# A change to a kernel

A Trainium2 kernel in raw Bass. Each change is traced through the code before it is run; then its result is given, and at the end why.

## The inputs

The reference program's inputs, by name, type and shape:

~~~text
x: float32 [2, 1024, 256]
ctx_1024: float32 [2, 77, 256]
mask_Bx1x1xS2_ik0: int32 [2, 1, 1, 77]
mask_1x1xSxS2_ik0: int32 [1, 1, 1024, 77]
L0_xattn_Wq1: float32 [16, 256, 16]
L0_xattn_Wk1: float32 [16, 256, 16]
L0_xattn_Wv1: float32 [16, 256, 16]
L0_xattn_bv1: float32 [16, 16]
L0_xattn_Wq2: float32 [16, 256, 16]
L0_xattn_Wk2: float32 [16, 256, 16]
L0_xattn_Wv2: float32 [16, 256, 16]
L0_xattn_bv2: float32 [16, 16]
L0_xattn_g1: float32 [256]
L0_xattn_be1: float32 [256]
L0_xattn_g2: float32 [256]
L0_xattn_be2: float32 [256]
L0_xattn_g3: float32 [256]
L0_xattn_be3: float32 [256]
L0_xattn_Wf1: float32 [256, 1024]
L0_xattn_bf1: float32 [1024]
L0_xattn_Wf2: float32 [1024, 256]
L0_xattn_bf2: float32 [256]
L0_ffn_W: float32 [256, 256]
L0_ffn_b: float32 [256]
L0_ffn_lora_down: float32 [4, 100]
L0_ffn_lora_up: float32 [50, 4]
L0_ffn_down_aux: float32 [100, 256]
L0_ffn_up_aux: float32 [256, 50]
L1_xattn_Wq: float32 [256, 256]
L1_xattn_bq: float32 [256]
L1_xattn_Wk: float32 [256, 256]
L1_xattn_bk: float32 [256]
L1_xattn_Wv: float32 [256, 256]
L1_xattn_bv: float32 [256]
L1_ffn_ln1_w: float32 [256]
L1_ffn_ln1_b: float32 [256]
L1_ffn_ln2_w: float32 [256]
L1_ffn_ln2_b: float32 [256]
L1_ffn_smha_sim: float32 [256, 8]
L1_ffn_smha_gates: float32 [8]
L1_ffn_q_proj: float32 [8, 256, 128]
L1_ffn_k_proj: float32 [8, 256, 128]
L1_ffn_v_proj: float32 [8, 256, 128]
L1_ffn_o_proj: float32 [8, 128, 256]
L1_ffn_moe_sim: float32 [256, 8]
L1_ffn_moe_gates: float32 [8]
L1_ffn_w1: float32 [8, 256, 256]
L1_ffn_w2: float32 [8, 256, 256]
~~~

## The kernel

This version passes the check below. Parts that the changes do not touch are left out, as marked.

~~~python
from contextlib import ExitStack
import concourse.bass as bass
from concourse import mybir
F32 = mybir.dt.float32
F32R = mybir.dt.float32r
BF16 = mybir.dt.bfloat16
I32 = mybir.dt.int32
ALU = mybir.AluOpType
ACT = mybir.ActivationFunctionType
AX = mybir.AxisListType
P = 128
B, S, D, T = 2, 1024, 256, 77
N = B * S
TILES = N // P
TPB = S // P
HEADS, HD = 16, 16
KC = D // P
FF = 1024
FCH = FF // P
EXPERTS = 8
HA = 128
# ... lines 22 to 25 left out
GROUPS = B * HEADS // GRP
# ... lines 27 to 32 left out
HH = HEADS // 2
PIECES = [(lo, min(P, HH * T - lo)) for lo in range(0, HH * T, P)]
PIECE_HEADS = [(lo // T, (lo + rows - 1) // T + 1) for lo, rows in PIECES]
BCAST = ["bv1", "bv2", "g1", "be1", "g2", "be2", "g3", "be3", "bf2", "lb", "bv3",
         "n1w", "n1b", "n2w", "n2b"]
STEPS = [(tt, c) for tt in range(TPB) for c in range(2) if tt < 4 * (c + 1)]
MIXED = [0, 7, 6, 1, 2, 5, 4, 3]
LEAD, NEGAT, PVAT, STEPC, MAXC, OUTAT = 16, 12, 2, 600, 1000, 5
PROJ_STEPS = 8 + 1 + TPB // 2
def norm_order():
# ... lines 43 to 54 stand in the diff
    for k in range(4):
        yield "n2", k
NORMS = list(norm_order())
def attention_plan():
    for n in range(GROUPS + 1):
# ... lines 60 to 64 left out
        for u in range(units):
            if n > 0:
                tt, c = STEPS[u // GRP]
                yield "score", n - 1, tt, c, u % GRP
            if u == 1 and n > 1:
                yield "evac", n - 2
            if u == OUTAT and n > 1:
                yield "out", n - 2
            if u == 20 and n in (5, 6):
                yield "norm", n - 5
            if u == 20 and n in (6, 7):
                yield "turn", n - 6
            if n == 0:
                for m in ((2 * u, 2 * u + 1) if u < len(maxima) // 2 else ()):
                    yield ("max", n) + maxima[m]
                    done += 1
                if u < PROJ_STEPS:
                    yield "project", n, u
            while done < len(maxima) and (sum(maxima_work[:done + 1]) * sum(steps_work[:-LEAD])
                                          <= sum(steps_work[:u + 1]) * sum(maxima_work)):
                yield ("max", n) + maxima[done]
                done += 1
            if u == units - NEGAT and n < GROUPS:
                assert done == len(maxima)
                yield "neg", n
            if n > 0 and u % GRP == PVAT and u > GRP:
                yield ("pv", n - 1) + STEPS[u // GRP - 1]
        if n > 0:
            yield ("pv", n - 1) + STEPS[-1]
    yield "evac", GROUPS - 1
    yield "out", GROUPS - 1
def build(nc, a, out, stop=None):
    ctx = ExitStack()
    with ctx:
        def sb(name, shape, dt):
            return ctx.enter_context(nc.sbuf_tensor(name, shape, dt))
        def sem(name):
            return ctx.enter_context(nc.semaphore(name))
        X = sb("X", [P, TILES, D], F32)
# ... lines 104 to 109 stand in the diff
        ARENA = sb("ARENA", [P, 31696], F32)
        TRR = nc.alloc_sbuf_tensor_at("TRR", [P, KC, N], F32R, offset=tr_at)
        PS = ctx.enter_context(nc.psum_tensor("PS", [P, 8, 512], F32))
        def bc(name):
            return BC[:, BCAST.index(name), :]
        def region(lo, n, pattern=None, parts=P, **kw):
            v = ARENA[0:parts, lo:lo + n]
            return v.rearrange(pattern, **kw) if pattern else v
        def part(name, lo, n, pattern, **kw):
            return nc.alloc_sbuf_tensor_at(name, [P, n], F32R, offset=arena_at + 4 * lo)[:, :].rearrange(pattern, **kw)
        def w6(n):
            return W6[:, n * KC * D:(n + 1) * KC * D].rearrange("p (k f) -> p k f", k=KC)
# ... lines 122 to 133 left out
        tmp = sb("tmp", [P, 2, D], F32)
        ctxT = sb("ctxT", [P, KC, B * T], F32)
        bf1c = sb("bf1c", [P, FCH], F32)
# ... lines 137 to 153 left out
        PARTS = [region(12288 + 1536 * s, 1536).bitcast(BF16).rearrange("p (c s) -> p c s", c=3)
# ... lines 155 to 161 left out
        mrest = region(30128, P, parts=GRP * TPB)
        mparts = region(30256, 3 * P, parts=GRP * TPB).bitcast(BF16).rearrange("p (u c s) -> p u c s", u=2, c=3)
        negm = region(30640, 2 * GRP * TPB, "p (u m) -> p u m", u=2)
        rsum = region(30704, GRP * TPB)
        QT = region(0, 4096, "p (g s) -> p g s", g=2)
        KBD = region(4096, B * 2 * 8 * T, "p (b g h t) -> p b g h t", b=B, g=2, h=8)
        VBD = region(6560, 4 * 5 * HH * VW, "p (b g j h e) -> p b g j h e", b=B, g=2, j=len(PIECES), h=HH)
        EX = [region(9280 + HH * T * s, HH * T, "p (h t) -> p h t", h=HH) for s in range(4)]
        PTS = [region(11744 + 640 * s, 640, "p (j s) -> p j s", s=P) for s in range(4)]
        KTX = region(29136, 2 * B * T, "p (g t) -> p g t", g=2)
# ... lines 172 to 184 stand in the diff
        LD2 = region(21504, 256, parts=50)
        UPT = region(21760, 256, parts=50)
        LDT = region(22016, 4, parts=100)
        LUT = region(22020, 50, parts=4)
        WQKV = region(15312, 6144, "p (k e f) -> p k e f", k=KC, e=EXPERTS)
        WQKVP = [part(f"WQKVP{w}", lo, 6144, "p (k e f) -> p k e f", k=KC, e=EXPERTS) for w, lo in enumerate((21456, 15312))]
        WO = region(27600, 2048, "p (e f) -> p e f", e=EXPERTS)
        W1 = region(15312, 4096, "p (k e f) -> p k e f", k=KC, e=EXPERTS)
        W1P = [part(f"W1P{w}", lo, 4096, "p (k e f) -> p k e f", k=KC, e=EXPERTS) for w, lo in enumerate((19408, 15312))]
        W2 = region(23504, 4096, "p (e k f) -> p e k f", e=EXPERTS, k=KC)
        W2P = [part(f"W2P{w}", lo, 4096, "p (e k f) -> p e k f", e=EXPERTS, k=KC) for w, lo in enumerate((0, 23504))]
        TRP = [[TRR[:, :, :], part(f"TRL{n}", lo, 4096, "p (k s) -> p k s", k=KC)] for n, lo in enumerate((0, 10240))]
# ... lines 197 to 202 left out
        PT1 = W6[:, 2048:3072].rearrange("p (t s) -> p t s", t=TPB)
        ATT = BC[:, 6:10, :].rearrange("p n f -> p (n f)").rearrange("p (e f) -> p e f", e=EXPERTS)
        ATTT = TR[:, :, N - 4 * P:N]
        RANK = tmp[:, :, :].rearrange("p u (i e j) -> p u i e j", i=4, e=EXPERTS)
        LG = region(14848, 8 * 4 * EXPERTS, "p (u n) -> p u n", u=8)
        INT = [part(f"INT{s}", (4096, 6144, 8192, 27600)[s], 2048, "p (w c s) -> p w c s", w=2, c=KC) for s in range(4)]
        INTF = [region(29648 + 512 * s, 512) for s in range(4)]
        scratch = nc.dram_tensor("qk_parts", [B, 2, D, 3, S], BF16, kind="Internal").ap()
# ... lines 211 to 216 left out
        ln_ready = sem("ln_ready")
# ... lines 218 to 238 left out
        ss_ready = sem("ss_ready")
        ssr_ready = sem("ssr_ready")
        gate_in = sem("gate_in")
        gate_exp = sem("gate_exp")
# ... lines 243 to 248 stand in the diff
        w1_split = sem("w1_split")
        w2_split = sem("w2_split")
        sims_split = sem("sims_split")
        int_ready = sem("int_ready")
        stored = sem("stored")
        loads = {"wq1": 1, "wk1": 1, "wv1": 1, "ctx": 1, "bc": 1, "wq2": 1, "wk2": 1, "wv2": 1, "bf1": 1, "bq3": 1,
                 "bk3": 1, "sims": 2, "gates": 2, "wf1": 1, "wf2": 1, "wt": 1, "lora": 4, "w1": 1, "w2": 1,
                 "wq3": 1, "wk3": 1, "wv3": 1, "wqkv": 1, "wo": 1, "masks": 2}
# ... lines 257 to 259 left out
        def loaded(eng, name):
            eng.wait_ge(load_sem[name], 16 * loads[name])
        last_use = {}
        uses = {}
        full_count = [0] * 8
        free_count = [0] * 8
        def claim(key, banks, readers=1, signals=1):
# ... lines 267 to 277 left out
            uses[key] = (banks[0], full_count[banks[0]], free_count[banks[0]])
        def filled(ins, key):
            ins.then_inc(bank_full[uses[key][0]], 1)
        def arrived(eng, key):
            eng.wait_ge(bank_full[uses[key][0]], uses[key][1])
        def released(ins, key):
            ins.then_inc(bank_free[uses[key][0]], 1)
        def drained(eng, key):
            eng.wait_ge(bank_free[uses[key][0]], uses[key][2])
        def ln_count(name, i):
            return 4 * NORMS.index((name, i // 4)) + i % 4 + 1
        def chunk_at(u, first, every):
            c, rest = divmod(u - first, every)
            return c if rest == 0 and 0 <= c < 4 else None
        block = ctx.enter_context(nc.Block())
        @block.tensor
# ... lines 294 to 301 stand in the diff
            def turn(name, norm, src, c, banks=(0, 1)):
                for i in range(4 * c, 4 * c + 4):
                    bank = banks[i % 2]
                    claim((name, i), [bank])
                    pe.wait_ge(ln_ready, ln_count(norm, i))
                    for k in range(KC):
                        ins = nc.tensor.transpose(PS[:, bank, P * k:P * k + P], src[:, i, P * k:P * k + P], ident[:, :])
                    filled(ins, (name, i))
            def turned(name, c):
                for i in range(4 * c, 4 * c + 4):
                    drained(pe, (name, i))
            def qk_transposes(i):
# ... lines 314 to 317 left out
                filled(ins, ("qk1", i))
            pe.wait_ge(consts, 1)
            def project(b, step):
                banks = ((2, 3, 4, 5, 6, 7), (6, 7, 4, 5))[b]
                if step == 0:
                    for c in (2 * b, 2 * b + 1):
                        turn("t_in", "in", H, c, ((0, 1), (4, 5))[b])
                    for c in (2 * b, 2 * b + 1):
                        turned("t_in", c)
                if step < 8:
                    g, w, c = step // 4, step // 2 % 2, step % 2
                    loaded(pe, ("wq1", "wk1")[w])
# ... lines 330 to 332 left out
                    for k in range(KC):
                        ins = mm(PS[:, bank, :], w6(w)[:, k, P * g:P * g + P],
                                 TR[:, k, S * b + 512 * c:S * b + 512 * c + 512], start=k == 0, stop=k == KC - 1)
                    filled(ins, key)
                elif step > 8:
                    loaded(pe, "wv1")
                    for m in (2 * step - 18, 2 * step - 17):
                        i = TPB * b + m
                        bank = banks[(8 + m) % len(banks)]
                        claim(("v1", i), [bank])
                        for k in range(KC):
                            ins = mm(PS[:, bank, 0:D], TR[:, k, P * i:P * i + P], w6(2)[:, k, :], start=k == 0, stop=k == KC - 1)
                        filled(ins, ("v1", i))
# ... lines 346 to 355 left out
            def queries(layer, wq, c):
                loaded(pe, wq[1])
                for g in range(2):
                    key = ("q", layer, c, g)
                    claim(key, [4 + g])
                    for k in range(KC):
                        ins = mm(PS[:, 4 + g, :], wq[0][:, k, P * g:P * g + P],
                                 TR[:, k, 512 * c:512 * c + 512], start=k == 0, stop=k == KC - 1)
                    filled(ins, key)
            def gate_input(n, u, first, every):
                for m in range(4):
                    c = chunk_at(u, first + m, every)
                    if c is not None:
# ... lines 369 to 372 left out
                        pe.wait_ge(ln_ready, ln_count(("n1", "n2")[n], i))
# ... lines 374 to 397 left out
            for op, n, *at in attention_plan():
# ... lines 399 to 401 left out
                elif op == "max":
# ... lines 403 to 406 left out
                    for c in range(st // 4 + 1):
                        cols = min(512, P * (st + 1) - 512 * c)
# ... lines 409 to 422 left out
                elif op == "score":
# ... lines 424 to 426 left out
                    lo = max(P * tt, 512 * c)
# ... lines 428 to 437 left out
                elif op == "pv":
# ... lines 439 to 443 left out
                    lo = max(P * tt, 512 * c)
# ... lines 445 to 451 left out
                elif op == "turn":
                    pe.wait_ge(ln_ready, ln_count("g1", 4 * n + 3))
# ... lines 454 to 488 left out
            def cross(layer):
                pe.wait_ge(kv_ready, 2 * B * (layer + 1))
# ... lines 491 to 498 left out
                def context_values():
                    wv = W3[:, 1, :, :] if layer else w6(5)
                    loaded(pe, "wv3" if layer else "wv2")
                    for b in range(B):
                        pe.wait_ge(crep_ready, B * layer + b + 1)
                        crep = CREP[layer][b].rearrange("p k h t -> p k (h t)")
                        for j, (lo, rows) in enumerate(PIECES):
# ... lines 506 to 509 left out
                            for k in range(KC):
                                ins = mm(PS[0:rows, bank, 0:2 * HD * (h1 - h0)].rearrange("p (g f) -> p g f", g=2), crep[:, k, lo:lo + rows],
                                         wv[:, k, :].rearrange("p (g f) -> p g f", g=2)[:, :, HD * h0:HD * h1],
                                         start=k == 0, stop=k == KC - 1)
                            filled(ins, key)
                def turn_probs(u):
                    pe.wait_ge(ex_ready, UNITS * layer + u + 1)
                    ex = EX[u % 4].rearrange("p h t -> p (h t)")
                    for m in range(2):
                        claim(("px", layer, u, m), [4 + m])
                        for j, (lo, rows) in list(enumerate(PIECES))[4 * m:4 * m + 4]:
                            col = P * (j % 4)
                            ins = nc.tensor.transpose(PS[0:rows, 4 + m, col:col + P], ex[:, lo:lo + rows], ident[:, :])
                        filled(ins, ("px", layer, u, m))
                def values(u):
# ... lines 525 to 527 left out
                    if u == 0:
                        pe.wait_ge(vx_ready, B * len(PIECES) * (layer + 1))
                    drained(pe, ("px", layer, u, 0))
                    drained(pe, ("px", layer, u, 1))
                    for j, (lo, rows) in enumerate(PIECES):
                        ins = mm(PS[:, 6 + t % 2, VW * HH * g:VW * HH * (g + 1)], PTS[u % 4][0:rows, j, :],
                                 VBD[0:rows, t // TPB, g, j, :, :], start=j == 0, stop=j == len(PIECES) - 1)
                    if g == 1:
                        filled(ins, ("ox", layer, t))
                for u in range(-2, UNITS + 1):
                    if layer == 0 and (u + 2) % 8 == 0 and 0 < u + 2 < UNITS:
                        c = (u + 2) // 8
                        if c >= 2:
                            turn("t_g1", "g1", H, c)
                            turned("t_g1", c)
                        queries(0, (w6(3), "wq2"), c)
# ... lines 544 to 549 left out
                    if u >= 1:
                        values(u - 1)
                    if layer == 0:
                        low_rank(u)
# ... lines 554 to 596 stand in the diff
            for i in range(TILES):
                if i in (1, 2):
                    for u in range(39, 43) if i == 1 else (43,):
                        gate_input(0, u, 15, 8)
                for e in range(EXPERTS):
# ... lines 602 to 606 left out
                    filled(mm3(PS[:, bank, 0:3 * HA], lambda w, k: TRP[0][w][:, k, P * i:P * i + P],
# ... lines 608 to 611 left out
            loaded(pe, "wo")
            def row_scores(i):
                b, st = i // TPB, i % TPB
                drained(pe, ("qk1", i))
                claim(("s1", i), [0, 1])
                for c in range(st // 4 + 1):
                    cols = min(512, P * (st + 1) - 512 * c)
                    diag = c == st // 4
                    ins = mm(PS[:, c, 0:cols], QK1[:, 0, P * i:P * i + P],
                             QK1[:, 1, S * b + 512 * c:S * b + 512 * c + cols], stop=not diag)
                    if diag:
                        ins = mm(PS[:, c, cols - P:cols], identb[:, :], maskq[:, :], start=False)
                filled(ins, ("s1", i))
            row_scores(0)
            for i in range(TILES + 2):
                if i + 1 < TILES:
                    row_scores(i + 1)
                if 0 < i <= TILES:
# ... lines 630 to 634 left out
                    filled(ins, ("at", t))
                if i < TILES:
                    drained(pe, ("s1", i))
                    claim(("p1", i), [2, 3])
                    for tt in range(i % TPB + 1):
                        ins = nc.tensor.transpose(PS[:, 2 + tt // 4, P * (tt % 4):P * (tt % 4) + P],
                                                  P1[i % 2][:, P * tt:P * tt + P], ident[:, :])
                    filled(ins, ("p1", i))
# ... lines 643 to 682 left out
        def _(sp):
            def wload(name, dst, key, pattern="(k p) f -> p k f", **kw):
                load(sp, name, dst, a[key].rearrange(pattern, **kw))
            xd = a["x"].rearrange("(i p) d -> p i d", p=P)
            for k in range(4):
                sp.dma_start(X[:, 4 * k:4 * k + 4, :], xd[:, 4 * k:4 * k + 4, :]).then_inc(x_in[k], 16)
                if k == 0:
                    wload("wq1", w6(0), "wq1", p=P)
                    wload("wk1", w6(1), "wk1", p=P)
            load(sp, "ctx", ctxT[:, :, :], a["ctxT"].rearrange("(k p) t -> p k t", p=P))
            wload("wv1", w6(2), "wv1", p=P)
            load(sp, "bc", BC[:, :, :], a["bcast"].rearrange("(o n) d -> o n d", o=1).broadcast_to([P, len(BCAST), D]))
            for n, name in enumerate(("wq2", "wk2", "wv2")):
                wload(name, w6(3 + n), name, p=P)
            load(sp, "bf1", bf1c[:, :], a["bf1"])
            load(sp, "bq3", bq3c[:, :], a["bq3"])
            load(sp, "bk3", bk3c[:, :], a["bk3"])
            for n, name in enumerate(("sim1", "sim2")):
                load(sp, "sims", sims[:, n, :, :], a[name].rearrange("(k p) e -> p k e", p=P))
            for n, name in enumerate(("gates1", "gates2")):
                load(sp, "gates", gates[:, n, :],
                     a[name].rearrange("(o e) -> o e", o=1).broadcast_to([P, EXPERTS]))
            def load_pack(n):
                b, h0 = n // 4, GRP * (n % 4)
                for w, packs, order in ((0, PACKQ, QPART), (1, PACKK, KPART)):
                    src = scratch[b, w].rearrange("(h e) c s -> c e h s", h=HEADS)
                    for r, part in enumerate(order):
                        sp.dma_start(packs[n % SLOTS][HD * r:HD * r + HD, :, :],
                                     src[part, :, h0:h0 + GRP, :]).then_inc(pack_in[n % SLOTS], 16)
# ... lines 712 to 723 left out
            for n in range(GROUPS):
# ... lines 725 to 728 left out
                if 1 <= n < GROUPS - 2:
                    arrived(sp, ("score", n - 1, TPB - 1, 1, GRP - 1))
                    load_pack(n + 2)
            sp.wait_ge(sa_used, 4)
            load(sp, "lora", DAUX, a["daux"])
            load(sp, "lora", UPT, a["upT"])
            load(sp, "lora", LDT, a["ldT"])
# ... lines 736 to 747 stand in the diff
            drained(sp, ("lin", TILES - 1))
            arrived(sp, ("vx", 1, B - 1, len(PIECES) - 1))
            sp.wait_ge(kv_ready, 2 * B * 2)
            load(sp, "wqkv", WQKV, a["wqkv"].rearrange("(k p) e f -> p k e f", p=P))
            wload("wo", WO, "wo", "e p f -> p e f")
# ... lines 753 to 756 left out
            for c in range(8):
                for m in (2 * c % 4, 2 * c % 4 + 1):
                    drained(sp, ("m2", EXPERTS * (c // 2) + EXPERTS - 1, m))
                sp.dma_start(od[:, 2 * c:2 * c + 2, :], X[:, 2 * c:2 * c + 2, :]).then_inc(stored, 16)
            sp.wait_ge(stored, 16 * 8)
        @block.scalar
        def _(act):
            def evacuate(name, c):
                for i in range(4 * c, 4 * c + 4):
                    arrived(act, (name, i))
                    released(nc.scalar.copy(TR[:, :, P * i:P * i + P],
                                            PS[:, uses[(name, i)][0], 0:D].rearrange("p (k s) -> p k s", k=KC)), (name, i))
            def gate_input(n, u, first, every):
                for m in range(4):
                    c = chunk_at(u, first + m, every)
                    if c is not None:
# ... lines 773 to 777 left out
                        src = PS[:, uses[key][0], 0:D].rearrange("p (k s) -> p k s", k=KC)
                        nc.scalar.copy(TRP[n][0][:, :, P * i:P * i + P], src)
                        released(nc.scalar.copy(TRF[:, m], src), key)
                c = chunk_at(u, first, every)
                if c is not None:
                    for i in range(4 * c, 4 * c + 4):
                        act.wait_ge(ln_ready, ln_count(("n1", "n2")[n], i))
# ... lines 785 to 792 left out
            def project(b, step):
# ... lines 794 to 796 left out
                if step < 8:
# ... lines 798 to 802 left out
                    nc.scalar.copy(PARTS[u // 2 % 4][:, 0, 512 * (u % 2):512 * (u % 2) + 512],
                                   PS[:, uses[key][0], :]).then_inc(hi_ready, 1)
# ... lines 805 to 841 left out
            def context(layer):
                for g in range(2):
# ... lines 844 to 846 left out
                    else:
                        ins = nc.scalar.activation(KTX[:, g, :], PS[:, 4 + g, 0:B * T], ACT.Identity, bias=bk3c[:, g:g + 1])
                    released(ins, ("kx", layer, g))
            def queries(layer, c):
                for g in range(2):
                    key = ("q", layer, c, g)
                    arrived(act, key)
                    src, dst = PS[:, 4 + g, :], QT[:, g, 512 * c:512 * c + 512]
                    if layer == 0:
                        ins = nc.scalar.copy(dst, src)
                    else:
                        ins = nc.scalar.activation(dst, src, ACT.Identity, bias=bq3c[:, g:g + 1])
                    released(ins, key)
            def cross(layer):
                for u in range(-2, UNITS + 1):
# ... lines 862 to 869 left out
                    if layer and 4 <= u < 4 + 3 * EXPERTS and (u - 4) % 3 == 0:
                        e = (u - 4) // 3
                        loaded(act, "wqkv")
                        nc.scalar.copy(WQKVP[0][:, :, e, :], WQKV[:, :, e, :]).then_inc(wqkv_upper, 1)
                    if u >= 1:
                        if u >= 5:
                            arrived(act, ("ox", layer, (u - 5) // 2))
                        for m in range(2):
                            key = ("px", layer, u - 1, m)
                            arrived(act, key)
                            rows, cols = ((P, 4), (PIECES[4][1], 1))[m]
                            released(nc.scalar.copy(PTS[(u - 1) % 4][0:rows, 4 * m:4 * m + cols, :],
                                                    PS[0:rows, 4 + m, 0:P * cols].rearrange("p (j s) -> p j s", s=P)), key)
                    if layer == 0 and (u + 2) % 8 == 0 and 0 < u + 2 < UNITS:
                        if u + 2 >= 16:
                            evacuate("t_g1", (u + 2) // 8)
                        queries(0, (u + 2) // 8)
                    if layer:
                        gate_input(0, u - 1, 15, 8)
            context(0)
            queries(0, 0)
            cross(0)
# ... lines 892 to 913 stand in the diff
                gate_input(0, u, 15, 8)
            for i in range(TILES):
                arrived(act, ("qk1", i))
                ins = nc.scalar.copy(QK1[:, :, P * i:P * i + P], PS[:, 2 + i % 2, 0:2 * P].rearrange("p (w s) -> p w s", w=2))
                released(ins, ("qk1", i))
            def row_probs(i):
                cols = P * (i % TPB + 1)
# ... lines 921 to 923 left out
                ins = nc.scalar.activation(P1[i % 2][:, 0:cols], PS[:, 0:2, :].rearrange("p b s -> p (b s)")[:, 0:cols], ACT.Exp,
                                           bias=l1s[:, i % 2, 0:1], scale=HA ** -0.5, accum_out=l1s[:, i % 2, 1:2])
                released(ins, ("s1", i))
            row_probs(0)
            for i in range(TILES + 2):
                gate_input(1, i - 1, 8, 4)
                gate_exponentials(1, i, 8, 4)
                if i < TILES:
# ... lines 932 to 934 left out
                    cols = P * (i % TPB + 1)
                    released(nc.scalar.copy(PT1.rearrange("p t s -> p (t s)")[:, 0:cols],
                                            PS[:, 2:4, :].rearrange("p b s -> p (b s)")[:, 0:cols]), ("p1", i))
                if i + 1 < TILES:
                    row_probs(i + 1)
                if 0 < i <= TILES:
# ... lines 941 to 944 left out
                    released(nc.scalar.copy(ATTT, PS[:, 5:7, :]), ("at", t))
# ... lines 946 to 949 left out
            for n in range(4 * EXPERTS):
                if n >= 4:
                    arrived(act, ("m2", n - 4, 3))
                for ic in range(2):
# ... lines 954 to 957 left out
                    src = PS[:, uses[key][0], :]
# ... lines 959 to 961 left out
        def _(dve):
# ... lines 963 to 971 left out
            def layernorm(src, dst, tiles, scale=None, shift=None):
                statistics(src, tiles)
                if scale:
                    center(src, dst, tiles, scale)
                    divide_by_spread(dst, tiles, shift)
                else:
                    norms[0] += 1
                    dve.wait_ge(rstd_ready, norms[0])
                    for i in tiles:
                        v.tensor_scalar(dst[:, i, :], src[:, i, :], mv[:, i, 0:1], rstd[:, i:i + 1],
                                        ALU.subtract, ALU.mult).then_inc(ln_ready, 1)
# ... lines 983 to 996 left out
            def divide_by_spread(dst, tiles, shift):
                norms[0] += 1
                dve.wait_ge(rstd_ready, norms[0])
                for i in tiles:
                    v.scalar_tensor_tensor(out=tile_of(dst, i), in0=tile_of(dst, i), scalar=rstd[:, i:i + 1], in1=bc(shift),
                                           op0=ALU.mult, op1=ALU.add).then_inc(ln_ready, 1)
            batches = [list(range(4 * k, 4 * k + 4)) for k in range(4)]
# ... lines 1004 to 1007 left out
            def project(b, step):
# ... lines 1009 to 1016 left out
                if 0 < step < 9:
                    t = 8 * b + step - 1
                    part = PARTS[t // 2 % 4]
                    dve.wait_ge(mid_ready, t + 1)
                    drained(dve, ("qk", b, (step - 1) // 4, (step - 1) // 2 % 2, (step - 1) % 2))
                    v.tensor_tensor(part[:, 2, 512 * (t % 2):512 * (t % 2) + 512], REST[t % 3],
                                    part[:, 1, 512 * (t % 2):512 * (t % 2) + 512], ALU.subtract).then_inc(parts_ready, 1)
# ... lines 1024 to 1047 left out
            def context_values(layer):
                bias = bc(("bv2", "bv3")[layer]).rearrange("p (g h e) -> p g h e", g=2, h=HH)
# ... lines 1050 to 1058 left out
                for j in (len(PIECES) - 2, len(PIECES) - 1):
                    drained(dve, ("vx", layer, B - 1, j))
                for b in range(B):
                    for j, (lo, rows) in enumerate(PIECES):
                        h0, h1 = PIECE_HEADS[j]
                        part = VBD[0:rows, b, :, j, h0:h1, :]
                        v.tensor_tensor(part[:, :, :, 0:HD], part[:, :, :, 0:HD],
                                        part[:, :, :, HD:VW].broadcast_to([rows, 2, h1 - h0, HD]), ALU.mult).then_inc(vx_ready, 1)
            loaded(dve, "sims")
            v.tensor_tensor(simsq[:, :, :, :], sims[:, :, :, :], sims[:, :, :, :], ALU.mult).then_inc(sim_ready, 1)
            def unit_columns():
# ... lines 1070 to 1076 left out
                v.tensor_tensor(simparts[:, 1], sims[:, :, :, :], simparts[:, 0].bitcast(F32), ALU.subtract).then_inc(sims_split, 1)
# ... lines 1078 to 1086 left out
            for op, n, *at in attention_plan():
# ... lines 1088 to 1098 left out
                elif op == "neg":
# ... lines 1100 to 1109 left out
                    v.tensor_tensor(mparts[:, n % 2, 2, :], mrest, mparts[:, n % 2, 1, :],
                                    ALU.subtract).then_inc(mparts_ready, 1)
# ... lines 1112 to 1148 left out
            def gate_input(n, u, first, every):
                c = chunk_at(u, first + 4, every)
                if c is not None:
                    for m in range(4):
                        i = 4 * c + m
                        drained(dve, (("t_n1", "t_n2")[n], i))
                        v.tensor_tensor(TRP[n][1][:, :, P * i:P * i + P], TRF[:, m],
                                        TRP[n][0][:, :, P * i:P * i + P].bitcast(F32), ALU.subtract).then_inc(lower_ready, 1)
# ... lines 1157 to 1162 left out
            def gate(n, c):
# ... lines 1164 to 1185 left out
                v.tensor_tensor(l[4], l[1], s[0].unsqueeze(2).broadcast_to(per), ALU.subtract).then_inc(gate_in, 1)
# ... lines 1187 to 1202 left out
            def cross(layer):
                x = X if layer else H
                def shift(u):
# ... lines 1206 to 1213 left out
                    if layer:
# ... lines 1215 to 1221 left out
                        v.tensor_reduce(most, ex, AX.X, ALU.max).then_inc(most_ready, 1)
# ... lines 1223 to 1226 left out
                def divide(t):
# ... lines 1228 to 1233 left out
                    released(ins, key)
                    drained(dve, key)
                    link(v.tensor_tensor(x[:, t, :], x[:, t, :], tmp[:, t % 2, :], ALU.add))
                    if t % 4 == 3:
                        if layer:
                            statistics(x, batches[t // 4])
                        else:
                            layernorm(x, H, batches[t // 4], "g2", "be2")
                for u in range(UNITS + 3 if layer == 0 else 39):
# ... lines 1243 to 1254 left out
                    else:
                        c = chunk_at(u, 11, 8)
                        if c is not None:
                            norms[0] += 1
                            dve.wait_ge(rstd_ready, norms[0])
                            for i in batches[c]:
                                v.tensor_scalar(H[:, i, :], X[:, i, :], mv[:, i, 0:1], rstd[:, i:i + 1],
                                                ALU.subtract, ALU.mult).then_inc(ln_ready, 1)
                            dve.wait_ge(ln_ready, ln_count("ffn", 4 * c + 3))
                        c = chunk_at(u, 12, 8)
                        if c is not None:
                            statistics(H, batches[c])
                        c = chunk_at(u, 13, 8)
                        if c is not None:
                            if c >= 2:
                                dve.wait_ge(ss_ready, 4 * (c - 1))
                            center(H, NBX, batches[c], "n1w")
                        c = chunk_at(u, 14, 8)
                        if c is not None:
# ... lines 1274 to 1299 stand in the diff
                if i in (1, 2):
                    for u in range(39, 44) if i == 1 else (44, 45):
                        gate_input(0, u, 15, 8)
                for e in range(EXPERTS):
                    key = ("qkv", i, e)
                    arrived(dve, key)
                    src, w = PS[:, uses[key][0], 0:3 * HA], rw[:, 0, i, e:e + 1]
# ... lines 1307 to 1310 left out
                    released(ins, key)
                    drained(dve, key)
            def row_max(i):
                arrived(dve, ("s1", i))
                s = l1s[:, i % 2, :]
                link(v.tensor_reduce(s[:, 3:4], PS[:, 0:2, :].rearrange("p b s -> p (b s)")[:, 0:P * (i % TPB + 1)],
                                     AX.X, ALU.max, negate=True))
                v.tensor_scalar(s[:, 0:1], s[:, 3:4], HA ** -0.5, None, ALU.mult).then_inc(bias_ready, 1)
            row_max(0)
            for i in range(TILES + 6):
                if 0 < i <= TILES:
# ... lines 1322 to 1329 left out
                    released(v.scalar_tensor_tensor(out=ATT, in0=PS[:, 4, 0:HA].unsqueeze(1).broadcast_to(full), scalar=s[:, 2:3],
# ... lines 1331 to 1334 left out
                if 1 < i <= TILES + 1:
# ... lines 1336 to 1338 left out
                    released(v.tensor_tensor(H[:, t, :], H[:, t, :], PS[:, 7, 0:D], ALU.add), key)
                c = chunk_at(i, 5, 4)
                if c is not None:
                    drained(dve, ("o1", 4 * c + 3))
                    statistics(H, batches[c])
# ... lines 1344 to 1355 left out
            for n in range(4 * EXPERTS + 2):
                if n < 4 * EXPERTS:
                    for ic in range(2):
                        drained(dve, ("m1", n, ic))
                        v.tensor_tensor(INT[n % 4][:, 1, ic, :], INTF[(2 * n + ic) % 4], INT[n % 4][:, 0, ic, :].bitcast(F32),
                                        ALU.subtract).then_inc(int_ready, 1)
                if n >= 2:
                    c, e = (n - 2) // EXPERTS, (n - 2) % EXPERTS
                    for m in range(4):
# ... lines 1365 to 1371 left out
                        released(ins, key)
        @block.gpsimd
        def _(pool):
# ... lines 1375 to 1404 left out
            def split(raw, upper, lower, done):
                link(g.tensor_copy(upper, raw))
                g.tensor_tensor(lower, raw, upper.bitcast(F32), ALU.subtract).then_inc(done, 1)
# ... lines 1408 to 1412 left out
                    arrived(pool, ("px", 1, u - 4, 1))
                elif u == 0:
                    arrived(pool, ("ox", 0, TILES - 1))
                g.memset(EX[u % 4], MASKED / HD ** -0.5).then_inc(fill_ready, 1)
# ... lines 1417 to 1423 stand in the diff
                    for s in range(SLOTS):
                        link(g.memset(PACKK[s][ROWS:ROWS + 3, :, :], 1.0))
                    g.memset(mparts[:, :, :, :], 0.0).then_inc(consts, 1)
                    loaded(pool, "ctx")
                    arrived(pool, ("v1", TILES - 1))
                    pool.wait_ge(parts_ready, 16)
                    for b in range(B):
# ... lines 1431 to 1434 left out
                if (name, k) == ("g1", 1):
                    arrived(pool, ("score", GROUPS - 1, TPB - 1, 1, GRP - 1))
                    arrived(pool, ("kx", 0, 0))
                    link(g.memset(VBD, 0.0))
                    flag = VBD.rearrange("p b g j h e -> p (b g) j h e")[:, :, :, :, HD]
                    link(g.memset(flag, 1.0))
                    link(g.affine_select(out=flag, in_=flag, compare_op=ALU.is_ge, fill=0.0, base=0,
# ... lines 1442 to 1449 stand in the diff
                fill(u)
            for u in range(42):
                if u < UNITS:
                    h0 = HH * (u % 2)
                    pool.wait_ge(most_ready, u + 1)
                    g.tensor_tensor(EX[u % 4], EX[u % 4], mx[:, 0, h0:h0 + HH].unsqueeze(2).broadcast_to([P, HH, T]),
                                    ALU.subtract).then_inc(shift_ready, 1)
# ... lines 1457 to 1465 left out
                if 4 <= u < 4 + 3 * EXPERTS and (u - 4) % 3 == 0:
                    e = (u - 4) // 3
                    pool.wait_ge(wqkv_upper, e + 1)
                    g.tensor_tensor(WQKVP[1][:, :, e, :], WQKV[:, :, e, :], WQKVP[0][:, :, e, :].bitcast(F32),
                                    ALU.subtract).then_inc(wqkv_split, 1)
            loaded(pool, "w1")
            for k in range(4):
                for e in (2 * k, 2 * k + 1):
                    split(W1[:, :, e, :], W1P[0][:, :, e, :], W1P[1][:, :, e, :], w1_split)
                power("n2", k)
                lengths(1, k)
            loaded(pool, "w2")
            for e in range(EXPERTS):
                split(W2[:, e], W2P[0][:, e], W2P[1][:, e], w2_split)
def _layout(inputs):
    import numpy as np
    f = {k: np.asarray(v) for k, v in inputs.items()}
    r = {"x": f["x"].reshape(N, D), "ctxT": f["ctx_1024"].reshape(B * T, D).T}
    for n in (1, 2):
        for w in "qkv":
            r[f"w{w}{n}"] = f[f"L0_xattn_W{w}{n}"].transpose(1, 0, 2).reshape(D, D)
    for w in "qkv":
        r[f"w{w}3"] = f[f"L1_xattn_W{w}"].T
    r |= {"bq3": f["L1_xattn_bq"], "bk3": f["L1_xattn_bk"], "bf1": f["L0_xattn_bf1"], "wf1": f["L0_xattn_Wf1"],
          "wf2": f["L0_xattn_Wf2"], "wt": f["L0_ffn_W"].T, "daux": f["L0_ffn_down_aux"], "upT": f["L0_ffn_up_aux"].T,
          "ldT": f["L0_ffn_lora_down"].T, "luT": f["L0_ffn_lora_up"].T}
    r["wqkv"] = np.concatenate([f[f"L1_ffn_{w}_proj"].transpose(1, 0, 2) for w in "qkv"], axis=2)
    r |= {"wo": f["L1_ffn_o_proj"], "w1": f["L1_ffn_w1"].transpose(1, 0, 2), "w2": f["L1_ffn_w2"].reshape(EXPERTS * D, D), "sim1": f["L1_ffn_smha_sim"],
# ... lines 1494 to 1514 left out
~~~

## The check

Each version is built for the chip and then run in the instruction-level simulator with its race detector on. The run must end, and the outputs must be finite and agree with the reference within bounds. A version can fail by a data race, a semaphore race, a deadlock, NaN or inf, wrong values, a read of memory that it has not written, or a refusal by the build. The simulator fills memory that was never written with NaN and refuses most reads of bytes that still belong to an earlier tile.

## Change 1, to the kernel above

~~~diff
--- before.py
+++ after.py
@@ -43,12 +43,12 @@
     for name in ("in", "g1", "g2"):
         for k in range(4):
             yield name, k
-    for s in range(1, 6):
-        if s >= 2:
-            yield "xat", s - 2
-        if s <= 4:
-            yield "g3", s - 1
-            yield "lin", s - 1
+    for s in range(5):
+        if s > 0:
+            yield "xat", s - 1
+        if s < 4:
+            yield "g3", s
+            yield "lin", s
     for k in range(4):
         yield "ffn", k
         yield "n1", k
@@ -104,6 +104,7 @@
         H = sb("H", [P, TILES, D], F32)
         tr_at = nc.sbuf_base
         TR = sb("TR", [P, KC, N], F32)
+        w6_at = nc.sbuf_base
         W6 = sb("W6", [P, 6 * KC * D], F32)
         BC = sb("BC", [P, len(BCAST), D], F32)
         arena_at = nc.sbuf_base
@@ -172,13 +173,18 @@
         CREP = [[v.rearrange("p (k h t) -> p k h t", k=KC, h=HH) for v in pair]
                 for pair in ((region(27904, 1232), W6[:, 0:1232]), (region(23504, 1232), region(24736, 1232)))]
         W3 = region(14612, 1024, "p (w k f) -> p w k f", w=2, k=KC)
-        MASKS = region(11744, 616).bitcast(I32).rearrange("p (i t) -> p i t", i=TPB)
-        MASKB = region(12360, 154).bitcast(I32).rearrange("p (b t) -> p b t", b=B)
+        MASKS = region(4096, 616).bitcast(I32).rearrange("p (i t) -> p i t", i=TPB)
+        MASKB = region(4712, 154).bitcast(I32).rearrange("p (b t) -> p b t", b=B)
         KEEP = W6[:, 0:TILES * T].bitcast(I32).rearrange("p (i t) -> p i t", i=TILES)
         KEEPF = W6[:, TILES * T:2 * TILES * T].rearrange("p (i t) -> p i t", i=TILES)
-        HT = [region(23504 + 4096 * s, 4096, "p (f s) -> p f s", f=FCH) for s in range(2)]
         WF1 = region(16384, 2048, "p (k f) -> p k f", k=KC)
-        WF2 = region(18432, 2048, "p (f d) -> p f d", f=FCH)
+        WF1P = [part(f"WF1P{w}", lo, 2048, "p (k f) -> p k f", k=KC) for w, lo in enumerate((18432, 16384))]
+        WF2 = region(9280, 2048, "p (f d) -> p f d", f=FCH)
+        WF2P = [part(f"WF2P{w}", lo, 2048, "p (f d) -> p f d", f=FCH) for w, lo in enumerate((11328, 9280))]
+        HT = [part(f"HT{w}", lo, 4096, "p (f s) -> p f s", f=FCH) for w, lo in enumerate((23504, 27600))]
+        HTF = [region(20992 + 512 * s, 512) for s in range(4)]
+        TRG = [nc.alloc_sbuf_tensor_at(f"TRG{s}", [P, KC, 512], F32R, offset=w6_at + 4096 * s)[:, :, :] for s in range(2)]
+        TRGF = region(13376, 1024, "p (i k s) -> p i k s", i=4, k=KC)
         WEFF = region(20480, 512, "p (k f) -> p k f", k=KC)
         DAUX = region(20992, 256, parts=100)
         LD1 = region(21248, 256, parts=4)
@@ -243,6 +249,11 @@
         rw_ready = sem("rw_ready")
         bias_ready = sem("bias_ready")
         lower_ready = sem("lower_ready")
+        trg_ready = sem("trg_ready")
+        ht_ready = sem("ht_ready")
+        wf1_split = sem("wf1_split")
+        wf2_upper = sem("wf2_upper")
+        wf2_split = sem("wf2_split")
         most_ready = sem("most_ready")
         wqkv_upper = sem("wqkv_upper")
         wqkv_split = sem("wqkv_split")
@@ -294,8 +305,8 @@
         def _(pe):
             def mm(o, lhsT, rhs, start=True, stop=True, **kw):
                 return nc.tensor.matmul(o, lhsT, rhs, start=start, stop=stop, **kw)
-            def mm3(o, lhs, rhs):
-                terms = [(k, l, r) for k in range(KC) for l, r in ((0, 0), (0, 1), (1, 0))]
+            def mm3(o, lhs, rhs, pieces=KC):
+                terms = [(k, l, r) for k in range(pieces) for l, r in ((0, 0), (0, 1), (1, 0))]
                 for n, (k, l, r) in enumerate(terms):
                     ins = mm(o, lhs(l, k), rhs(r, k), start=n == 0, stop=n == len(terms) - 1)
                 return ins
@@ -554,43 +565,40 @@
                     else:
                         gate_input(0, u, 15, 8)
             cross(0)
-            loaded(pe, "wf1")
-            loaded(pe, "wf2")
-            for s in range(7):
+            pe.wait_ge(wf1_split, 4)
+            turn("t_g2", "g2", H, 0)
+            for s in range(5):
                 if s < 4:
-                    turn("t_g2", "g2", H, s)
-                    turned("t_g2", s)
+                    pe.wait_ge(trg_ready, 4 * s + 4)
                     for f in range(FCH):
                         key = ("f1", s, f)
                         claim(key, [2 + f % 4])
-                        for k in range(KC):
-                            ins = mm(PS[:, 2 + f % 4, :], WF1[:, k, P * f:P * f + P], TR[:, k, 512 * s:512 * s + 512],
-                                     start=k == 0, stop=k == KC - 1)
-                        filled(ins, key)
-                if 2 <= s < 6:
-                    turn("t_lin", "lin", H, s - 2)
-                    turned("t_lin", s - 2)
+                        trg = (TRR[:, :, 512 * s:512 * s + 512], TRG[s % 2])
+                        filled(mm3(PS[:, 2 + f % 4, :], lambda w, k: WF1P[w][:, k, P * f:P * f + P], lambda w, k: trg[w][:, k, :]), key)
+                if s > 0:
+                    turn("t_lin", "lin", H, s - 1)
+                    turned("t_lin", s - 1)
                     drained(pe, "l3")
-                    for i in range(4 * s - 8, 4 * s - 4):
+                    for i in range(4 * s - 4, 4 * s):
                         claim(("lin", i), [2 + i % 4])
                         for k in range(KC):
                             ins = mm(PS[:, 2 + i % 4, 0:D], TR[:, k, P * i:P * i + P], WEFF[:, k, :], start=k == 0, stop=k == KC - 1)
                         filled(ins, ("lin", i))
-                if 1 <= s < 5:
-                    for f in range(FCH - 4, FCH):
-                        drained(pe, ("f1", s - 1, f))
-                    for i in range(4 * s - 4, 4 * s):
+                if s < 3:
+                    turn("t_g2", "g2", H, s + 1)
+                if s < 4:
+                    pe.wait_ge(ht_ready, FCH * (s + 1))
+                    pe.wait_ge(wf2_split, 4)
+                    for i in range(4 * s, 4 * s + 4):
                         claim(("f2", i), [6 + i % 2])
-                        for f in range(FCH):
-                            ins = mm(PS[:, 6 + i % 2, 0:D], HT[(s - 1) % 2][:, f, P * (i % 4):P * (i % 4) + P], WF2[:, f, :],
-                                     start=f == 0, stop=f == FCH - 1)
-                        filled(ins, ("f2", i))
-                if s >= 3:
-                    turn("t_xat", "xat", H, s - 3)
-                    turned("t_xat", s - 3)
-                    queries(1, (w6(5), "wq3"), s - 3)
-                if s == 5:
+                        filled(mm3(PS[:, 6 + i % 2, 0:D], lambda w, f: HT[w][:, f, P * (i % 4):P * (i % 4) + P],
+                                   lambda w, f: WF2P[w][:, f, :], FCH), ("f2", i))
+                if s == 4:
                     context(1, (W3[:, 0, :, :], "wk3"))
+                if s > 0:
+                    turn("t_xat", "xat", H, s - 1)
+                    turned("t_xat", s - 1)
+                    queries(1, (w6(5), "wq3"), s - 1)
             cross(1)
             for u in range(UNITS + 1, 39):
                 gate_input(0, u, 15, 8)
@@ -736,12 +744,12 @@
             load(sp, "lora", LUT, a["luT"])
             wload("wt", WEFF, "wt", p=P)
             wload("wf1", WF1, "wf1", p=P)
-            wload("wf2", WF2, "wf2", "(f p) d -> p f d", p=P)
             for n, name in enumerate(("wk3", "wv3")):
                 wload(name, W3[:, n, :, :], name, p=P)
             arrived(sp, ("vx", 0, B - 1, len(PIECES) - 1))
             wload("wq3", w6(5), "wq3", p=P)
             arrived(sp, ("ox", 0, TILES - 1))
+            wload("wf2", WF2, "wf2", "(f p) d -> p f d", p=P)
             load(sp, "masks", MASKS, a["mask_st"].rearrange("(i p) t -> p i t", p=P))
             load(sp, "masks", MASKB,
                  a["mask_bt"].rearrange("(o b) t -> o b t", o=1).broadcast_to([P, B, T]))
@@ -892,22 +900,37 @@
             loaded(act, "bf1")
             loaded(act, "bq3")
             loaded(act, "bk3")
-            for s in range(7):
+            def evacuate_parts(c):
+                for i in range(4 * c, 4 * c + 4):
+                    key = ("t_g2", i)
+                    arrived(act, key)
+                    if c > 0:
+                        act.wait_ge(trg_ready, 4 * c)
+                    src = PS[:, uses[key][0], 0:D].rearrange("p (k s) -> p k s", k=KC)
+                    nc.scalar.copy(TRR[:, :, P * i:P * i + P], src)
+                    released(nc.scalar.copy(TRGF[:, i % 4], src), key)
+            evacuate_parts(0)
+            for s in range(5):
                 if s < 4:
-                    evacuate("t_g2", s)
-                    if s >= 2:
-                        arrived(act, ("f2", 4 * (s - 2) + 3))
+                    if s > 0:
+                        arrived(act, ("f2", 4 * s - 1))
                     for f in range(FCH):
                         key = ("f1", s, f)
                         arrived(act, key)
-                        released(nc.scalar.activation(HT[s % 2][:, f, :], PS[:, 2 + f % 4, :], ACT.Relu, bias=bf1c[:, f:f + 1]), key)
-                if 2 <= s < 6:
-                    evacuate("t_lin", s - 2)
-                if s >= 3:
-                    evacuate("t_xat", s - 3)
-                    queries(1, s - 3)
-                if s == 5:
+                        if FCH * s + f >= 4:
+                            act.wait_ge(ht_ready, FCH * s + f - 3)
+                        src, bias = PS[:, 2 + f % 4, :], bf1c[:, f:f + 1]
+                        nc.scalar.activation(HTF[f % 4], src, ACT.Relu, bias=bias)
+                        released(nc.scalar.activation(HT[0][:, f, :], src, ACT.Relu, bias=bias), key)
+                if s > 0:
+                    evacuate("t_lin", s - 1)
+                if s < 3:
+                    evacuate_parts(s + 1)
+                if s == 4:
                     context(1)
+                if s > 0:
+                    evacuate("t_xat", s - 1)
+                    queries(1, s - 1)
             cross(1)
             for u in range(UNITS, 45):
                 gate_exponentials(0, u, 15, 8)
@@ -1274,26 +1297,33 @@
                             divide_by_spread(NBX, batches[c], "n1b")
                         gate_input(0, u, 15, 8)
             cross(0)
-            for s in range(1, 6):
-                if s >= 2:
-                    for i in batches[s - 2]:
+            loaded(dve, "wf2")
+            for n in range(4):
+                v.tensor_copy(WF2P[0][:, 2 * n:2 * n + 2, :], WF2[:, 2 * n:2 * n + 2, :]).then_inc(wf2_upper, 1)
+            for n in range(4):
+                dve.wait_ge(wf2_upper, n + 1)
+                v.tensor_tensor(WF2P[1][:, 2 * n:2 * n + 2, :], WF2[:, 2 * n:2 * n + 2, :],
+                                WF2P[0][:, 2 * n:2 * n + 2, :].bitcast(F32), ALU.subtract).then_inc(wf2_split, 1)
+            for s in range(5):
+                if s > 0:
+                    for i in batches[s - 1]:
                         arrived(dve, ("lin", i))
                         released(v.tensor_tensor(tmp[:, i % 2, :], PS[:, 2 + i % 4, 0:D], bc("lb"), ALU.add), ("lin", i))
                         drained(dve, ("lin", i))
                         link(v.tensor_tensor(X[:, i, :], X[:, i, :], tmp[:, i % 2, :], ALU.add))
-                    layernorm(X, H, batches[s - 2])
-                if s <= 4:
-                    for i in batches[s - 1]:
+                    layernorm(X, H, batches[s - 1])
+                if s < 4:
+                    for i in batches[s]:
                         arrived(dve, ("f2", i))
                         released(v.tensor_tensor(tmp[:, i % 2, :], PS[:, 6 + i % 2, 0:D], bc("bf2"), ALU.add), ("f2", i))
                         drained(dve, ("f2", i))
                         link(v.tensor_tensor(H[:, i, :], H[:, i, :], tmp[:, i % 2, :], ALU.add))
-                    layernorm(H, H, batches[s - 1], "g3", "be3")
-                    dve.wait_ge(ln_ready, ln_count("g3", 4 * s - 1))
-                    for i in batches[s - 1]:
+                    layernorm(H, H, batches[s], "g3", "be3")
+                    dve.wait_ge(ln_ready, ln_count("g3", 4 * s + 3))
+                    for i in batches[s]:
                         ins = v.tensor_tensor(X[:, i, :], X[:, i, :], H[:, i, :], ALU.add)
                     link(ins)
-                    layernorm(X, H, batches[s - 1])
+                    layernorm(X, H, batches[s])
             context(1)
             cross(1)
             for i in range(TILES):
@@ -1417,7 +1447,23 @@
             def power(name, k):
                 pool.wait_ge(var_ready, NORMS.index((name, k)) + 1)
                 g.tensor_tensor(rstd[:, 4 * k:4 * k + 4], var[:, 4 * k:4 * k + 4], halves[:, 0:4], ALU.pow).then_inc(rstd_ready, 1)
+            def lower_parts(c):
+                for i in range(4 * c, 4 * c + 4):
+                    drained(pool, ("t_g2", i))
+                    if c >= 2:
+                        arrived(pool, ("f1", c - 2, FCH - 1))
+                    g.tensor_tensor(TRG[c % 2][:, :, P * (i % 4):P * (i % 4) + P], TRGF[:, i % 4],
+                                    TRR[:, :, P * i:P * i + P].bitcast(F32), ALU.subtract).then_inc(trg_ready, 1)
             for name, k in NORMS[:NORMS.index(("ffn", 0))]:
+                if (name, k) == ("g3", 0) or name == "xat" and k < 3:
+                    c = 0 if name == "g3" else k + 1
+                    for f in range(FCH):
+                        drained(pool, ("f1", c, f))
+                        if c > 0 and f == 0:
+                            arrived(pool, ("f2", 4 * c - 1))
+                        g.tensor_tensor(HT[1][:, f, :], HTF[f % 4], HT[0][:, f, :].bitcast(F32), ALU.subtract).then_inc(ht_ready, 1)
+                    if c < 3:
+                        lower_parts(c + 1)
                 power(name, k)
                 if (name, k) == ("in", 3):
                     link(g.memset(VEXT[:, :, :, HD:HD + 1], 1.0))
@@ -1442,8 +1488,15 @@
                                          pattern=[[0, 2 * B], [P, len(PIECES)], [-T, HH]], channel_multiplier=1))
                     g.affine_select(out=flag, in_=flag, compare_op=ALU.is_ge, fill=0.0, base=T - 1,
                                     pattern=[[0, 2 * B], [-P, len(PIECES)], [T, HH]], channel_multiplier=-1).then_inc(vbd_clear, 1)
-                if (name, k) == ("lin", 2):
-                    arrived(pool, ("f2", 11))
+                if (name, k) == ("g2", 1):
+                    loaded(pool, "wf1")
+                    for n in range(4):
+                        cols = slice(n * FF // 4, (n + 1) * FF // 4)
+                        split(WF1[:, :, cols], WF1P[0][:, :, cols], WF1P[1][:, :, cols], wf1_split)
+                if (name, k) == ("g2", 3):
+                    lower_parts(0)
+                if (name, k) == ("lin", 3):
+                    arrived(pool, ("f2", 15))
                     for b in range(B):
                         repeat_context(1, b)
             for u in range(3):
~~~

### Trace

1. Hunks in order.
   - `norm_order`: the g3/lin/xat loop is renumbered.
   - `w6_at` is recorded before `W6`.
   - Arena: MASKS goes to 4096, MASKB to 4712, WF2 to 9280. New WF1P, WF2P, HT pair, HTF, TRG (inside W6) and TRGF.
   - Five semaphores are added.
   - `mm3` gains `pieces`.
   - Tensor loop: five trips, three-term products for f1 and f2, banks 0–7.
   - Sync: the wf2 load moves behind ("ox",0,15).
   - Scalar: `evacuate_parts`, HTF and HT[0] writes.
   - Vector: WF2 split and a renumbered loop.
   - GpSimd: `lower_parts`, the HT[1] subtraction, the WF1 split, and the repeat_context gate moved to ("lin",3).

2. Norm order. The new generator gives g3 0, lin 0, xat 0, g3 1, lin 1, ..., xat 3. Vector trip s=0 runs batch 0 of g3, then lin. Trip 1 runs xat 0, g3 1, lin 1. Trip 4 runs xat 3 only. `ln_count("g3", 4 * s + 3)` names the last tile of batch s. The orders agree.

3. Arena spans, in floats.
   - WF1 is 16384–18432 and WF1P[0] is 18432–20480, the old WF2 place. WEFF follows at 20480–20992.
   - HTF is 20992–23040, over DAUX through LUT. HT is 23504–27600 and 27600–31696, exactly the arena end.
   - WF2 is 9280–11328 over EX. WF2P[0] is 11328–13376 over EX[3] and PTS. TRGF is 13376–14400, below W3 at 14612.
   - TRG[0] and TRG[1] are W6 floats 0–2048, inside w6(0) to w6(3). wq3 in w6(5) starts at 2560 and is untouched.

4. Can the WF2 load hit live EX or PTS? The queue has `arrived(sp, ("ox", 0, TILES - 1))` before `wload("wf2", ...)`. That key is filled by the last values matmul, after every px transpose. Vector's `loaded(dve, "wf2")` then covers its WF2P[0] writes. The lower half overwrites WF2 in place, chunk by chunk, behind `wf2_upper` n+1. No early write is possible.

5. Can the next user of EX overwrite WF2P[1]? `fill(0..2)` memsets 9280–11128. It stands after the NORMS loop, in which ("lin",3) does `arrived(pool, ("f2", 15))`. All f2 matmuls precede that fill, so the change from 11 to 15 covers both EX and CREP[1] at 23504–25968, now under HT[0].

6. WF1. `split` runs four times at ("g2",1) after `loaded(pool, "wf1")`, giving `wf1_split` 4, the value the tensor queue awaits. The load stands ahead of the ox wait on sync, so it does not depend on what follows cross(0). The slices are 256 columns and four cover FF=1024. WF1P[1] is in place over WF1, with `link` between the two instructions.

7. First trip. The tensor queue turns t_g2 chunk 0 on banks 0 and 1. Scalar writes TRR and TRGF[0..3] and releases on the second copy. ScalarE is strict FIFO, so that release covers both. GpSimd at ("g2",3) drains each key and increments `trg_ready` to 4, and f1(0) waits 4. TRG overlies wq2 in w6(3), whose last reader is in cross(0), ahead of the t_g2 transposes in TensorE's order. PSUM pages of the Trainium skill state that matmuls complete in program order.

8. HTF reuse. At s=0, f=4 scalar waits `ht_ready` 1, which says HTF[0] of f=0 was read. At s=3, f=7 it waits 28, that is f=3 of the same chunk. GpSimd produces these at ("g3",0) without needing any g3 statistic first. HT[0] reuse waits `arrived(act, ("f2", 4 * s - 1))`; HT[1] has the same wait at f=0. Tensor reads both halves after `ht_ready` 8(s+1), and GpSimd had drained scalar's write before each increment. The buffers are single, but ordered.

9. Is there a cycle around GpSimd?
   - At ("g3",0) it does HT chunk 0, then `lower_parts(1)`, which needs scalar's `evacuate_parts(1)` and the tensor turn of chunk 1. Both follow f1(0) in trip 0 and need no g3 value. Tensor then issues f2(0), vector computes g3 0, and GpSimd reaches its power.
   - At ("xat",0) it needs f1(1), for which `trg_ready` is 8, then t_g2 chunk 2. That turn follows t_lin 0 and lin 0–3, which need power lin 0, already issued. Vector's xat 0 then waits for GpSimd, while t_xat 0 stands after t_g2 and f2 on tensor.
   - At ("xat",2) it needs f1(3), whose `trg_ready` is 16 from `lower_parts(3)` at ("xat",1).
   - Each trip moves on.

10. Scalar against tensor order. Tensor runs f1, t_lin, lin, t_g2, f2, context at s=4, t_xat, queries. Scalar runs f1, t_lin, parts, context, t_xat, queries. They match. Banks 0 and 1 pass from t_lin to t_g2 to t_xat through `claim`, so the dropped `turned("t_g2")` is replaced by `trg_ready`, which is behind both scalar copies.

11. TRG and TR reuse. `lower_parts(2)` rewrites TRG[0] after `arrived(pool, ("f1", 0, 7))`. TRGF is rewritten after `trg_ready` 4c. t_lin(s) overwrites TR chunk s in trip s+1, after f1(s) read TRR and after GpSimd's read. H batch s changes only after f2(s) arrives, later than its t_g2 turn. All ordered.

12. Operand legality. `mm3` gives 24 terms for FCH=8, with start on the first and stop on the last, N=256 in one bank. f1 uses N=512, one bank. Both halves are F32R tensors, written as such by scalar, vector or GpSimd. GpSimd's subtractions touch only SBUF, with HT[0] bitcast to F32. `drained` on GpSimd is a wait only, not a PSUM access.

13. HTF over the low-rank operands: low_rank is issued inside cross(0), and scalar's first HTF write waits for f1(0,0), later on the tensor queue. KTX at 29136 overlies HT[1]. Its layer 1 write waits for kx, issued at s=4 after f2(15). HT[1] is first written after cross(0), past the `kv_ready` wait, so KTX of layer 0 has been read.

14. MASKS at 4096–4712 and MASKB to 4866 lie over KBD (4096–6560). The load follows ox 15, so layer 0 reads of KBD are over. What remains is whether KEEP is made from MASKS before layer 1 writes KBD, whether those writes cover every element that layer 1 reads, and whether KEEP in W6 is written after f1(3) has read TRG. These lines are left out. What is printed shows vector's `context(1)` after trip 4, which has arrived ("lin",15), past f1(3); GpSimd's fills are past f2(15). No printed line reads MASKS or writes KEEP earlier, so no fault is shown.

15. Weighing. The count, order and alias checks all closed. The riskiest new access is the `fill` over WF2P[1], closed by `arrived(pool, ("f2", 15))`. Next is the placing of MASKS over KBD, whose reader is unseen. The forecast is that the version runs to its end and agrees with the reference, with a residual risk of a race or wrong mask at KBD.

Verdict before the run: it passes the check (chance of passing: 80 in 100).

### Result

The version passed the check.

## Why change 1 passed

A near version deadlocked:

~~~text
DeadlockException: Deadlock detected!
simulate(): machine quiescent with 10 timeline(s) still parked — deadlock:
  Core 0: ACT waits for PL, PL waits for DVE, DVE waits for PE, PE waits for ACT.
  Core 0: ACT is stuck at I-10399 (Activation, kernel.py:923): ht_ready (Sem164) is 8 and must be >= 9. PL I-15480 (TensorTensor, kernel.py:1463) would add 1, but comes 2 instructions after I-15477, where PL is stuck; 23 more instructions would add to it.
[cut]
~~~

From that version to this one:

~~~diff
--- before.py
+++ after.py
@@ -1456,12 +1456,13 @@
                                     TRR[:, :, P * i:P * i + P].bitcast(F32), ALU.subtract).then_inc(trg_ready, 1)
             for name, k in NORMS[:NORMS.index(("ffn", 0))]:
-                if name == "g3":
+                if (name, k) == ("g3", 0) or name == "xat" and k < 3:
+                    c = 0 if name == "g3" else k + 1
                     for f in range(FCH):
-                        drained(pool, ("f1", k, f))
-                        if k > 0 and f == 0:
-                            arrived(pool, ("f2", 4 * k - 1))
+                        drained(pool, ("f1", c, f))
+                        if c > 0 and f == 0:
+                            arrived(pool, ("f2", 4 * c - 1))
                         g.tensor_tensor(HT[1][:, f, :], HTF[f % 4], HT[0][:, f, :].bitcast(F32), ALU.subtract).then_inc(ht_ready, 1)
-                    if k < 3:
-                        lower_parts(k + 1)
+                    if c < 3:
+                        lower_parts(c + 1)
                 power(name, k)
                 if (name, k) == ("in", 3):
~~~

The order easiest to break is GpSimd's place for the lower half of chunk 1. Scalar has four HTF slots. At chunk 1, f=4, it waits `ht_ready, FCH * s + f - 3`, that is 8+4-3 = 9. Only GpSimd's subtraction for f=0 of that chunk supplies the ninth increment.

The near version put that subtraction under `if name == "g3":`, so chunk 1 came at ("g3",1), after `power("xat", 0)`. That power needs vector's xat 0 statistics. Vector needs ("lin", 0..3), which tensor issues only after all of f1(1). Tensor can still issue all eight f1(1) products, because scalar has released the banks of f=0 to 3; but the lin products need t_lin 0 evacuated and banks 2 to 5 released, and scalar does both only past its wait at f=4. Hence ACT, PL, DVE, PE, ACT, with `ht_ready` at 8 and 9 wanted. The count fits: one increment plus 23 more make 24, of 32 in all. I-15477 is likely the xat 0 power; the message does not name its source line.

The passing line `(name, k) == ("g3", 0) or name == "xat" and k < 3` with `c = 0 if name == "g3" else k + 1` runs chunk 1 before `power("xat", 0)`, so scalar can finish its f1(1) loop first. The rule comes from the code and the message: a queue cannot reach a later increment past its own blocked wait. On a chip the near version would likely hang too (not run).

The trace in hindsight. Step 9 decided it: it placed chunk 1's work at ("xat",0), ahead of that power, and followed tensor through f1(1), t_lin 0 and lin 0–3. Step 8 supplies the other link, scalar's `ht_ready` wait on HTF reuse; step 9 does not join the two into the four-engine ring that the near version met. Step 15 ranked the `fill` over WF2P[1] as riskiest instead. One sentence of step 8 is too wide: of the increments it names, GpSimd produces only those of chunk 0 at ("g3",0); those of chunks 1 to 3, number 28 included, come at ("xat",0) to ("xat",2), as step 9 has it. Step 14 rested on left-out lines for the reader of MASKS, the writer of KEEP and layer 1's writes to KBD. The pass settles that doubt for the simulator only.

To carry over. When one engine's work is moved between the waits of an in-order queue, and another engine has few slots waiting on it, follow the ring of engines at the first slot reuse of the second chunk. Check that the work stands before any wait that depends on that chunk being finished.
